# A change to a kernel

A Trainium2 kernel in Tile. Each change is traced through the code before it is run; then its result is given, and at the end why.

## The inputs

From the reference program:

~~~python
kernel_name = 'mk_seq_preln_d1_jaxref_r8_09df77'
_drawn_inputs = setup_inputs
def setup_inputs(seed: int=0):
    np.random.seed(seed)
    _w = jnp.asarray
    def _L0_attn_setup():
        import jax, jax.numpy as jnp
        import numpy as np
        HIDDEN = 512
        HEADS = 32
        D_K = HIDDEN // HEADS
        key = jax.random.key(seed)
        ks = jax.random.split(key, 5)
        scale = 1.0 / np.sqrt(HIDDEN)
        x = jax.random.normal(ks[0], (2, 256, HIDDEN), dtype=jnp.float32)
        w_q = jax.random.uniform(ks[1], (HIDDEN, HIDDEN), jnp.float32, -scale, scale)
        w_k = jax.random.uniform(ks[2], (HIDDEN, HIDDEN), jnp.float32, -scale, scale)
        w_v = jax.random.uniform(ks[3], (HIDDEN, HIDDEN), jnp.float32, -scale, scale)
        w_o = jax.random.uniform(ks[4], (HIDDEN, HIDDEN), jnp.float32, -scale, scale)
        return {'x': x, 'w_q': w_q, 'w_k': w_k, 'w_v': w_v, 'w_o': w_o}
    _L0_attn_in = _L0_attn_setup()
    def _L0_ffn_setup():
        import jax, jax.numpy as jnp
        import numpy as np
        import math
        SQRT7 = math.sqrt(7.0)
        EPS = 1e-05
        def int4_quant(x):
            beta = jnp.mean(jnp.abs(x), axis=-1, keepdims=True)
            x_q = jnp.clip(jnp.round(x * SQRT7 / (beta + EPS)), -8, 7)
            return x_q * (beta * SQRT7) / SQRT7
        def int8_quant(x):
            gamma = jnp.max(jnp.abs(x), axis=-1, keepdims=True)
            x_q = jnp.clip(jnp.round(x * 127.0 / (gamma + EPS)), -128, 127)
            return x_q * gamma / 127.0
        def bitlinear(x, w, scale):
            w_mean = jnp.mean(jnp.abs(w))
            w_q = jnp.clip(jnp.round(w / (w_mean + EPS)), -1.0, 1.0)
            w_eff = w_q * w_mean * scale
            return jnp.einsum('...i,oi->...o', x, w_eff)
        key = jax.random.key(seed)
        ks = jax.random.split(key, 4)
        H, I = (512, 1376)
        B, S = (2, 256)
        x = jax.random.normal(ks[0], (B, S, H), dtype=jnp.float32)
        w_gate = jax.random.uniform(ks[1], (I, H), jnp.float32, -1.0, 1.0) / np.sqrt(H)
        w_up = jax.random.uniform(ks[2], (I, H), jnp.float32, -1.0, 1.0) / np.sqrt(H)
        w_down = jax.random.uniform(ks[3], (H, I), jnp.float32, -1.0, 1.0) / np.sqrt(I)
        ones = jnp.ones((1,), jnp.float32)
        return {'x': x, 'w_gate': w_gate, 'w_up': w_up, 'w_down': w_down, 's_gate': ones, 's_up': ones, 's_down': ones}
    _L0_ffn_in = _L0_ffn_setup()
    _d = {'L0_attn_x': _L0_attn_in['x'], 'L0_attn_w_q': _L0_attn_in['w_q'], 'L0_attn_w_k': _L0_attn_in['w_k'], 'L0_attn_w_v': _L0_attn_in['w_v'], 'L0_attn_w_o': _L0_attn_in['w_o'], 'L0_ffn_w_gate': _L0_ffn_in['w_gate'], 'L0_ffn_w_up': _L0_ffn_in['w_up'], 'L0_ffn_w_down': _L0_ffn_in['w_down'], 'L0_ffn_s_gate': _L0_ffn_in['s_gate'], 'L0_ffn_s_up': _L0_ffn_in['s_up'], 'L0_ffn_s_down': _L0_ffn_in['s_down']}
    _x0 = _d['L0_attn_x']
    _d['L0_attn_x'] = jax.random.normal(jax.random.fold_in(jax.random.key(seed), 1), (2, 1024, 512), dtype=_x0.dtype)
    del _x0
    return _d
def setup_inputs(seed=0):
    import zlib
    import numpy as np
    out = dict(_drawn_inputs(seed))
    spreads = {}
    factors = {}
    for name, (base, spread) in spreads.items():
        noise = np.random.default_rng([zlib.crc32(name.encode()), seed]).standard_normal(out[name].shape)
        drawn = base * np.exp(spread * noise) if base else spread * noise
        out[name] = jnp.asarray(drawn.astype(out[name].dtype))
    for name, factor in factors.items():
        out[name] = (out[name] * factor).astype(out[name].dtype)
    return out
~~~

## The kernel

This version passes the check below.

~~~python
import math
from collections import deque
from contextlib import ExitStack
import concourse.bass as bass
import concourse.tile as tile
from concourse import mybir
from concourse._compat import with_exitstack
from concourse.masks import make_identity
F32 = mybir.dt.float32
F32R = mybir.dt.float32r
BF16 = mybir.dt.bfloat16
FP8 = mybir.dt.float8e4
I32 = mybir.dt.int32
AF = mybir.ActivationFunctionType
ALU = mybir.AluOpType
AX = mybir.AxisListType
PSUM = bass.MemoryType.PSUM
DRAM = bass.MemoryType.DRAM
P = 128
SQRT7 = math.sqrt(7.0)
EPS = 1e-5
MAGIC = 1.5 * 2.0**23
RSQRT_SEED = 0x5F3759DF
SWAP16 = list(range(16, 32)) + list(range(16))
class Fillers:
    def __init__(self):
        self.now = 0
        self.front, self.waiting, self.back = [], deque(), []
        self.done = set()
        self.scores = 0
        self.held = []
        self.kind = "o"
    @staticmethod
    def task(name, gen, after=()):
        return {"name": name, "gen": gen, "after": set(after), "wake": 0, "take": False, "kind": "", "short": False}
    def add(self, name, gen, after=(), back=False):
        (self.back if back else self.waiting).append(self.task(name, gen, after))
    def _bank(self):
        self.held = [x for x in self.held if x[1] is None or x[1] > self.now]
        kinds = [k for k, _ in self.held]
        if "o" not in kinds:
            return "o"
        return "s" if kinds.count("s") < self.scores else ""
    def _ready(self, task):
        if task["wake"] > self.now or not task["after"] <= self.done:
            return False
        return not task["take"] or self._bank()
    def _step(self, task, where):
        if task["take"]:
            task["take"] = False
            task["kind"] = self.kind = self._bank()
            self.held.append((task["kind"], None))
        try:
            what = next(task["gen"])
        except StopIteration:
            where.remove(task)
            self.done.add(task["name"])
            return 0.0
        if what[0] == "pe":
            return what[1]
        if what[0] == "gap":
            task["wake"] = self.now + what[1]
        elif what[0] == "take":
            task["take"] = True
            task["short"] = len(what) > 1
        else:
            task["short"] = False
            self.held.remove((task["kind"], None))
            self.held.append((task["kind"], self.now + 1))
        return 0.0
    def _fill(self, width):
        while self.waiting and len(self.front) < width:
            self.front.append(self.waiting.popleft())
    def run(self, budget, width=5, short=False):
        for task in list(self.back):
            if self._ready(task):
                self._step(task, self.back)
        self._fill(width)
        while budget > 0:
            task = next((t for t in self.front if self._ready(t) and t["short"] >= short), None)
            if task is None:
                break
            budget -= self._step(task, self.front)
            self._fill(width)
        self.now += 1
        return budget
    def turn(self):
        for task in list(self.back):
            if self._ready(task):
                self._step(task, self.back)
        self._fill(6)
        for task in list(self.front):
            while task in self.front and self._ready(task):
                if self._step(task, self.front):
                    break
        self.now += 1
    def ensure(self, *names):
        while not set(names) <= self.done:
            before = self.now
            self.run(1e9)
            assert self.now - before < 2 and self.now < 1e5, names
@with_exitstack
def kernel_body(
    ctx: ExitStack,
    tc: tile.TileContext,
    x: bass.AP,
    wqT: bass.AP,
    wkT: bass.AP,
    wvT: bass.AP,
    woT: bass.AP,
    wgT: bass.AP,
    wuT: bass.AP,
    wdT: bass.AP,
    s_gate: bass.AP,
    s_up: bass.AP,
    s_down: bass.AP,
    out: bass.AP,
):
    nc = tc.nc
    ctx.enter_context(tc.manual_schedule())
    B, S, H = x.shape
    I = wgT.shape[1]
    NT = S // P
    KC = H // P
    NG = H // P
    QB = 512
    NQ = S // QB
    TQ = QB // P
    FC = (I + P - 1) // P
    SCALE = 0.25
    LEAD = 2
    const = ctx.enter_context(tc.tile_pool(name="const", bufs=1))
    sb = ctx.enter_context(tc.tile_pool(name="sb", bufs=1))
    sp = ctx.enter_context(tc.tile_pool(name="sp", bufs=3))
    dram = ctx.enter_context(tc.tile_pool(name="dram", bufs=1, space=DRAM))
    ps_s = ctx.enter_context(tc.tile_pool(name="ps_s", bufs=3, space=PSUM))
    ps_a = ctx.enter_context(tc.tile_pool(name="ps_a", bufs=1, space=PSUM))
    ps_o = ctx.enter_context(tc.tile_pool(name="ps_o", bufs=1, space=PSUM))
    fill = Fillers()
    eye = sb.tile([P, 512], F32, tag="tmp", name="eye", bufs=3)[:, :P]
    make_identity(nc, eye)
    identb = const.tile([P, P], BF16, name="identb")
    nc.vector.tensor_copy(identb, eye)
    identr = const.tile([P, P], F32R, name="identr")
    nc.vector.tensor_copy(identr, eye)
    ident = identr.bitcast(F32)
    onesr = const.tile([P, P], F32R, name="onesr")
    nc.vector.memset(eye, 1.0)
    nc.vector.tensor_copy(onesr, eye)
    ones = onesr.bitcast(F32)
    lowrow = const.tile([P, 1], F32, name="lowrow")
    nc.vector.memset(lowrow, -1.0)
    for i in range(4):
        nc.vector.memset(lowrow[32 * i : 32 * i + 16, :], 0.0)
    second = const.tile([P, 1], I32, name="second")
    nc.vector.memset(second, 1)
    for i in range(4):
        nc.vector.memset(second[32 * i : 32 * i + 16, :], 0)
    negmagic = const.tile([P, 1], F32, name="negmagic")
    nc.vector.memset(negmagic, -MAGIC)
    mcols = [const.tile([P, TQ, P], F32R, name=f"mcols{k}") for k in range(2)]
    vst = [const.tile([P, 2, 4, 4, 32], F32, name=f"vst{k}") for k in range(1)]
    for m in mcols:
        nc.gpsimd.memset(m.bitcast(F32), 0.0)
    for v in vst:
        for s in range(2):
            nc.gpsimd.memset(v[:, s, :, :, 16 * (1 - s) : 16 * (1 - s) + 16], 1.0)
    s_sb = []
    wscale = [const.tile([P, 1], F32, name=f"wscale{m}") for m in range(3)]
    wg = const.tile([P, KC, I], FP8, name="wg")
    wu = const.tile([P, KC, I], FP8, name="wu")
    wd = const.tile([P, FC, H], FP8, name="wd")
    def wide(name):
        return sb.tile([P, 512], F32, tag="wide", name=name, bufs=6)
    def scores_psum(name):
        return ps_s.tile([P, 2, QB], F32, tag="s", name=name)
    def spare(name, dtype=F32, cols=512):
        if fill.kind == "s":
            return ps_s.tile([P, 2 * cols], dtype, tag="s", name=name)[:, :cols]
        return ps_o.tile([P, cols], dtype, tag="o", name=name)
    def inverse_root(dst, var, k, name):
        a = sp.tile([P, k], F32, tag="ra", name=f"ra_{name}")
        t = sp.tile([P, k], F32, tag="rt", name=f"rt_{name}")
        y = sp.tile([P, k], F32, tag="ry", name=f"ry_{name}")
        nc.vector.tensor_scalar(a, var, EPS, None, ALU.add)
        nc.vector.tensor_scalar(
            t.bitcast(I32), a.bitcast(I32), 1, None, ALU.logical_shift_right
        )
        nc.vector.tensor_scalar(
            y.bitcast(I32), t.bitcast(I32), -1, RSQRT_SEED, ALU.mult, ALU.add
        )
        for i in range(3):
            nc.vector.tensor_tensor(t, y, y, ALU.mult)
            nc.vector.scalar_tensor_tensor(t, t, -0.5, a, ALU.mult, ALU.mult)
            nc.vector.scalar_tensor_tensor(dst if i == 2 else y, t, 1.5, y, ALU.add, ALU.mult)
    xnT = {}
    def norm_inputs(b, half, fast):
        if half == 0:
            xnT[b] = sb.tile([P, KC, S], F32, tag="xnT", name=f"xnT{b}")
        tiles = range(4 * half, 4 * half + 4)
        xs = {}
        for t in tiles:
            xs[t] = wide(f"x_{b}_{t}")
            nc.sync.dma_start(xs[t], x[b, t * P : (t + 1) * P, :])
        yield ("gap", 4)
        mv = sp.tile([P, 4, 2], F32, tag="mv1", name=f"mv1_{b}_{half}")
        for i, t in enumerate(tiles):
            st = sp.tile([P, 6], F32, tag="bn", name=f"bn1_{b}_{t}")
            nc.vector.bn_stats(st, xs[t])
            nc.vector.bn_aggr(mv[:, i, :], st)
            yield ("gap", 1)
        r = sp.tile([P, 4], F32, tag="rstd1", name=f"rstd1_{b}_{half}")
        inverse_root(r, mv[:, :, 1], 4, f"1_{b}_{half}")
        yield ("gap", 0)
        for i, t in enumerate(tiles):
            xn = sb.tile([P, H], F32, tag="tmp", name=f"xn_{b}_{t}", bufs=3)
            (nc.vector if fast else nc.gpsimd).tensor_scalar(
                xn, xs[t], mv[:, i, 0:1], r[:, i : i + 1], ALU.subtract, ALU.mult
            )
            yield ("gap", 2)
            yield ("take",)
            ps = spare(f"psx_{b}_{t}")
            for c in range(KC):
                nc.tensor.transpose(ps[:, c * P : (c + 1) * P], xn[:, c * P : (c + 1) * P], ident)
            nc.scalar.copy(
                xnT[b][:, :, t * P : (t + 1) * P], ps.rearrange("p (c t) -> p c t", c=KC)
            )
            yield ("pe", 700.0)
            yield ("give",)
    qD = {
        (b, g, h): dram.tile([2, 8 * 32, QB], F32, name=f"qD_{b}_{g}_{h}")
        for b in range(B)
        for g in range(NG)
        for h in range(NQ)
    }
    kD = {(b, g): dram.tile([8 * 32, S], F32, name=f"kD_{b}_{g}") for b in range(B) for g in range(NG)}
    vD = {
        (b, g, s): dram.tile([P, NT, P], F32, name=f"vD_{b}_{g}_{s}")
        for b in range(B)
        for g in range(NG)
        for s in range(2)
    }
    wt = {}
    def proj_weights(ap, g, name):
        w = sb.tile([P, KC, P], F32, tag="w", name=name, bufs=4)
        nc.sync.dma_start(
            w, ap.rearrange("(c p) e -> p c e", p=P)[:, :, g * P : (g + 1) * P]
        )
        return w
    def project_qk(b, g, which, h):
        if which == 1 and h == 1:
            w = wt.pop((b, g))
        else:
            w = proj_weights((wqT, wkT)[which], g, f"w{'qk'[which]}_{b}_{g}_{h}")
            if which == 1:
                wt[b, g] = w
            yield ("gap", 4)
        yield ("take",)
        name = f"{'qk'[which]}_{b}_{g}_{h}"
        ps = spare(f"ps{name}")
        for c in range(KC):
            nc.tensor.matmul(
                ps, w[:, c, :], xnT[b][:, c, h * QB : (h + 1) * QB], start=(c == 0), stop=(c == KC - 1)
            )
            if c < KC - 1:
                yield ("pe", 860.0)
        hi = sb.tile([P, QB], F32R, tag="hi", name=f"hi_{name}", bufs=2)
        lo = sb.tile([P, QB], F32R, tag="lo", name=f"lo_{name}", bufs=2)
        full = sb.tile([P, QB], F32, tag="full", name=f"full_{name}", bufs=1)
        nc.scalar.copy(full, ps)
        nc.gpsimd.tensor_copy(hi, full)
        nc.gpsimd.tensor_tensor(lo, full, hi.bitcast(F32), ALU.subtract)
        yield ("pe", 860.0)
        yield ("give",)
        yield ("gap", 3)
        for l, part in enumerate((hi, lo)):
            if which == 0:
                dst = qD[b, g, h][l].rearrange("(e a d) q -> a e d q", a=2, d=16)
                for a in range(2):
                    nc.sync.dma_start(dst[a], part.bitcast(F32))
            else:
                dst = kD[b, g].rearrange("(e l d) q -> l e d q", l=2, d=16)[l]
                nc.sync.dma_start(dst[:, :, h * QB : (h + 1) * QB], part.bitcast(F32))
            yield ("gap", 1)
    def doubled(w, s, name):
        d = sb.tile([P, 2, QB], F32, tag="e", name=name, bufs=4)[:, 0, :]
        d = d.rearrange("p (c r a d) -> p c r a d", c=KC, r=4, a=2)
        src = w.rearrange("p c (r s d) -> p c r s d", s=2, d=16)[:, :, :, s, :]
        for a in range(2):
            nc.gpsimd.tensor_copy(d[:, :, :, a, :], src)
        return d.rearrange("p c r a d -> p c (r a d)")
    def first_qk(n, which, h, w):
        b, hq, g, s = steps[n]
        name = f"{'qk'[which]}1_{n}_{h}"
        ps = spare(f"ps{name}")
        for c in range(KC):
            nc.tensor.matmul(
                ps, w[:, c, :], xnT[b][:, c, h * QB : (h + 1) * QB], start=(c == 0), stop=(c == KC - 1)
            )
        if which == 0:
            qst[n] = [sb.tile([P, QB], F32R, tag="qst", name=f"qst_{n}_{l}", bufs=6) for l in range(2)]
            nc.scalar.copy(qst[n][0], ps)
            nc.vector.tensor_tensor(qst[n][1], ps, qst[n][0].bitcast(F32), ALU.subtract)
            return
        if h == 0:
            kst[n] = sb.tile([P, S], F32R, tag="kst", name=f"kst_{n}", bufs=3)
        hi = sb.tile([P, QB], F32R, tag="hi", name=f"hi_{name}", bufs=2)
        nc.scalar.copy(hi, ps)
        nc.vector.scalar_tensor_tensor(
            kst[n][:, h * QB : (h + 1) * QB], hi.bitcast(F32), lowrow, ps, ALU.mult, ALU.add
        )
    def step_k(n):
        b, _, g, s = steps[n]
        return kD[b, g].rearrange("(r s e) q -> s r e q", r=4, s=2)[s]
    def project_v(b, g, half):
        w = proj_weights(wvT, g, f"wv_{b}_{g}_{half}")
        yield ("gap", 4)
        yield ("take",)
        ps = spare(f"psv_{b}_{g}_{half}")
        for i in range(4):
            t = 4 * half + i
            for c in range(KC):
                nc.tensor.matmul(
                    ps[:, i * P : (i + 1) * P],
                    xnT[b][:, c, t * P : (t + 1) * P],
                    w[:, c, :],
                    start=(c == 0),
                    stop=(c == KC - 1),
                )
            if i < 3:
                yield ("pe", 940.0)
        v = vst[0]
        src = ps.rearrange("p (t r s d) -> p t r s d", t=4, r=4, s=2)
        for s in range(2):
            nc.scalar.copy(v[:, s, :, :, 16 * s : 16 * s + 16], src[:, :, :, s, :])
        for s in range(2):
            nc.scalar.dma_start(
                vD[b, g, s][:, 4 * half : 4 * half + 4, :],
                v[:, s].rearrange("p t r e -> p t (r e)"),
            )
        yield ("pe", 940.0)
        yield ("give",)
    steps = [
        (b, h, g, s) for b in range(B) for h in range(NQ) for g in range(NG) for s in range(2)
    ]
    kst, qst, vt = {}, {}, {}
    pm, mrow = {}, {}
    def load_k(n):
        kst[n] = sb.tile([P, S], F32R, tag="kst", name=f"kst_{n}", bufs=3)
        nc.sync.dma_start(kst[n].bitcast(F32), step_k(n))
    def load_q(n):
        b, h, g, s = steps[n]
        qst[n] = []
        for l in range(2):
            q = sb.tile([P, QB], F32R, tag="qst", name=f"qst_{n}_{l}", bufs=6)
            rows = qD[b, g, h][l].rearrange("(r s e) q -> s r e q", r=4, s=2)[s]
            nc.sync.dma_start(q.bitcast(F32), rows)
            qst[n].append(q)
    def load_v(n):
        b, h, g, s = steps[n]
        vt[n] = sb.tile([P, NT, 4, 32], F32, tag="v", name=f"v_{n}", bufs=2)
        nc.sync.dma_start(vt[n].rearrange("p t r e -> p (t r e)"), vD[b, g, s].rearrange("p t e -> p (t e)"))
    def max_scores(n, i):
        kh, t = divmod(i, TQ)
        if i == 0:
            pm[n] = sp.tile([P, TQ, 2, 4], F32, tag="pm", name=f"pm_{n}")
        ps = [scores_psum(f"psm_{n}_{i}_{j}") for j in range(2)]
        for l in range(2):
            for r in range(4):
                rows = slice(32 * r, 32 * r + 32)
                nc.tensor.matmul(
                    ps[r // 2][:, r % 2, :],
                    qst[n][l][rows, t * P : (t + 1) * P],
                    kst[n][rows, kh * QB : (kh + 1) * QB],
                    start=(l == 0),
                    stop=(l == 1),
                )
        for j in range(2):
            nc.vector.tensor_reduce(
                pm[n][:, t, kh, 2 * j : 2 * j + 2], ps[j], AX.X, ALU.max, negate=True
            )
    def max_parts(n):
        m = sp.tile([P, TQ, 4], F32, tag="m", name=f"m_{n}")
        p = pm.pop(n)
        nc.vector.tensor_tensor(m, p[:, :, 0, :], p[:, :, 1, :], ALU.min)
        cols = mcols[n % 2].rearrange("p t (r c) -> p t r c", r=4)
        nc.vector.tensor_copy(cols[:, :, :, 0], m)
        nc.vector.tensor_tensor(cols[:, :, :, 1], m, cols[:, :, :, 0].bitcast(F32), ALU.subtract)
    def max_rows(n):
        yield ("take", "short")
        ps = spare(f"psn_{n}")
        for t in range(TQ):
            nc.tensor.matmul(
                ps[:, t * P : (t + 1) * P], mcols[n % 2][:, t, :], identr, start=True, stop=True
            )
        mrow[n] = sb.tile([P, QB], F32R, tag="mrow", name=f"mrow_{n}", bufs=2)
        nc.scalar.copy(mrow[n], ps)
        yield ("pe", 700.0)
        yield ("give",)
    probs = {}
    def exp_scores(n, i):
        ps = [scores_psum(f"pse_{n}_{i}_{j}") for j in range(2)]
        for l in range(3):
            for r in range(4):
                rows = slice(32 * r, 32 * r + 32)
                if l < 2:
                    left, right = kst[n][rows, i * P : (i + 1) * P], qst[n][l][rows, :]
                else:
                    rows = slice(32 * r, 32 * r + 2)
                    left, right = onesr[rows, :], mrow[n][rows, :]
                nc.tensor.matmul(
                    ps[r // 2][:, r % 2, :], left, right, start=(l == 0), stop=(l == 2)
                )
        probs[n, i] = []
        for j in range(2):
            e = sb.tile([P, 2, QB], F32, tag="e", name=f"e_{n}_{i}_{j}", bufs=4)
            nc.scalar.activation(e, ps[j], AF.Exp, scale=SCALE)
            probs[n, i].append(e)
    acc, po, OT = {}, {}, {}
    def weigh_values(n, i):
        if i == 0:
            acc[n] = ps_a.tile([P, QB], F32, tag="a", name=f"pso_{n}")
        e = probs.pop((n, i))
        for r in range(4):
            nc.tensor.matmul(
                acc[n][32 * r : 32 * r + 32, :],
                vt[n][:, i, r, :],
                e[r // 2][:, r % 2, :],
                start=(i == 0),
                stop=(i == NT - 1),
            )
        if i == NT - 1:
            po[n] = sb.tile([P, QB], F32, tag="po", name=f"po_{n}", bufs=3)
            nc.scalar.copy(po[n], acc[n])
    def normalise(n):
        b, h, g, _ = steps[n]
        p0, p1 = po.pop(n - 1), po.pop(n)
        dD = dram.tile([4, 2, QB], F32, name=f"dD_{n}")
        rD = dram.tile([4, 2, QB], F32, name=f"rD_{n}")
        yield ("gap", 3)
        for s, p in enumerate((p0, p1)):
            nc.sync.dma_start(dD[:, s, :], p[16 * (1 - s) :: 32, :])
        yield ("gap", 3)
        k = 8 * QB // P
        den = sp.tile([P, k], F32, tag="den", name=f"den_{n}", bufs=2)
        nc.sync.dma_start(den, bass.AP(dD.tensor, dD.offset, [[k, P], [1, k]]))
        yield ("gap", 4)
        nc.vector.copy_predicated(p0, second.to_broadcast([P, QB]), p1)
        nc.vector.reciprocal(den, den)
        yield ("gap", 2)
        nc.sync.dma_start(bass.AP(rD.tensor, rD.offset, [[k, P], [1, k]]), den)
        yield ("gap", 3)
        rden = sb.tile([P, QB], F32, tag="rden", name=f"rden_{n}", bufs=1)
        nc.sync.dma_start(
            rden, bass.AP(rD.tensor, rD.offset, [[QB, 8], [0, 16], [1, QB]])
        )
        yield ("gap", 4)
        OT[b, h, g] = sb.tile([P, QB], F32, tag="OT", name=f"OT_{b}_{h}_{g}", bufs=5)
        nc.gpsimd.tensor_tensor(OT[b, h, g], p0, rden, ALU.mult)
    def normalise_last(n):
        b, h, g, _ = steps[n]
        p0, p1 = po.pop(n - 1), po.pop(n)
        den = sb.tile([P, QB], F32, tag="rden", name=f"den_{n}", bufs=1)
        nc.scalar.copy(den, acc.pop(n))
        ot = sb.tile([P, QB], F32, tag="OT", name=f"OT_{b}_{h}_{g}", bufs=5)
        for i in range(TQ):
            cols = slice(i * P, (i + 1) * P)
            nc.vector.copy_predicated(den[:, cols], second.to_broadcast([P, P]), p0[:, cols])
            nc.vector.copy_predicated(p0[:, cols], second.to_broadcast([P, P]), p1[:, cols])
            nc.vector.stream_shuffle(den[:, cols], den[:, cols], SWAP16)
            nc.vector.reciprocal(den[:, cols], den[:, cols])
            nc.vector.tensor_tensor(ot[:, cols], p0[:, cols], den[:, cols], ALU.mult)
        OT[b, h, g] = ot
    wo = []
    def load_wo():
        for g in range(NG):
            t = const.tile([P, H], F32, name=f"wo{g}")
            nc.sync.dma_start(t, woT[g * P : (g + 1) * P, :])
            wo.append(t)
        yield ("gap", 1)
    mats = (
        [
            (ap, [(c, n, P, min(512, I - n)) for c in range(KC) for n in range(0, I, 512)])
            for ap in (wgT, wuT)
        ]
        + [(wdT, [(c, 0, min(P, I - c * P), H) for c in range(FC)])]
    )
    wsum, whalf = {}, {}
    def load_raw(engine, m, i, name):
        ap, parts = mats[m]
        c, n, rows, cols = parts[i]
        t = sb.tile([P, 512], F32, tag=name, name=f"{name}{m}_{c}_{n}", bufs=2)
        engine.dma_start(t[:rows, :cols], ap[c * P : c * P + rows, n : n + cols])
        return t
    def weight_sums():
        for m in range(3):
            wsum[m] = const.tile([P, 12], F32, name=f"wsum{m}")
            nc.gpsimd.memset(wsum[m], 0.0)
        todo = [(m, i) for m in range(3) for i in range(len(mats[m][1]))]
        raw = deque()
        for k in range(len(todo) + 1):
            if k < len(todo):
                raw.append(load_raw(nc.scalar, *todo[k], "raw"))
            if k >= 1:
                m, i = todo[k - 1]
                c, n, rows, cols = mats[m][1][i]
                junk = sb.tile([P, 512], BF16, tag="junk", name=f"junk{m}_{i}", bufs=1)
                nc.scalar.activation(
                    junk[:rows, :cols],
                    raw.popleft()[:rows, :cols],
                    AF.Abs,
                    accum_out=wsum[m][:rows, i : i + 1],
                )
            yield ("gap", 2)
    def weight_means():
        tot = sp.tile([P, 3], F32, tag="wtot", name="wtot")
        for m in range(3):
            nc.vector.tensor_reduce(tot[:, m : m + 1], wsum[m], AX.X, ALU.add)
        yield ("take", "short")
        ps = spare("pswm")
        nc.tensor.matmul(ps[:, 0:3], ones, tot, start=True, stop=True)
        mean = sp.tile([P, 3], F32, tag="wmean", name="wmean")
        nc.vector.tensor_scalar(mean, ps[:, 0:3], 1.0 / (I * H), None, ALU.mult)
        yield ("pe", 200.0)
        yield ("give",)
        for m in range(3):
            nc.vector.tensor_tensor(wscale[m], mean[:, m : m + 1], s_sb[m], ALU.mult)
        h = const.tile([P, 3, 2], F32, name="whalf")
        nc.vector.tensor_scalar(h[:, :, 0], mean, EPS, 0.5, ALU.add, ALU.mult)
        nc.vector.tensor_scalar(h[:, :, 1], h[:, :, 0], -1.0, None, ALU.mult)
        whalf[0] = h
    def weight_quant(m):
        h = whalf[0]
        raw = {}
        parts = mats[m][1]
        raw[0] = load_raw(nc.gpsimd, m, 0, "raws")
        yield ("gap", 2)
        for i, (c, n, rows, cols) in enumerate(parts):
            if i + 1 < len(parts):
                raw[i + 1] = load_raw(nc.gpsimd, m, i + 1, "raws")
            w = raw.pop(i)[:rows, :cols]
            low = sb.tile([P, 512], BF16, tag="low", name=f"low{m}_{i}", bufs=1)[:rows, :cols]
            high = sb.tile([P, 512], BF16, tag="high", name=f"high{m}_{i}", bufs=1)[:rows, :cols]
            nc.gpsimd.tensor_scalar(low, w, h[:rows, m, 1:2], None, ALU.is_lt)
            nc.gpsimd.tensor_scalar(high, w, h[:rows, m, 0:1], None, ALU.is_gt)
            nc.gpsimd.tensor_tensor(
                (wg, wu, wd)[m][:rows, c, n : n + cols], high, low, ALU.subtract, saturate=False
            )
            yield ("gap", 4)
    x2, stat = {}, {}
    def output_proj(b, h, tiles):
        k = f"{b}_{h}_{tiles[0]}"
        w = len(tiles)
        xr = {}
        def residual(i):
            t = h * TQ + i
            xr[i] = wide(f"xr_{b}_{t}")
            nc.sync.dma_start(xr[i], x[b, t * P : (t + 1) * P, :])
        residual(tiles[0])
        mv = sp.tile([P, TQ, 2], F32, tag="mv2", name=f"mv2_{k}", bufs=2)[:, :w, :]
        for j, i in enumerate(tiles):
            if j + 1 < w:
                residual(tiles[j + 1])
            yield ("take",)
            ps = spare(f"psy_{b}_{h}_{i}")
            for g in range(NG):
                while (b, h, g) not in OT:
                    yield ("gap", 1)
                nc.tensor.matmul(
                    ps,
                    OT[b, h, g][:, i * P : (i + 1) * P],
                    wo[g],
                    start=(g == 0),
                    stop=(g == NG - 1),
                )
                if g < NG - 1:
                    yield ("pe", 860.0)
            x2[b, h, i] = sb.tile([P, H], F32, tag="x2", name=f"x2_{b}_{h}_{i}", bufs=6)
            nc.vector.tensor_tensor(x2[b, h, i], ps, xr.pop(i), ALU.add)
            yield ("pe", 860.0)
            yield ("give",)
            st = sp.tile([P, 6], F32, tag="bn", name=f"bn2_{b}_{h}_{i}")
            nc.vector.bn_stats(st, x2[b, h, i])
            nc.vector.bn_aggr(mv[:, j, :], st)
        r, neg, dev, beta, a, c3, cg = (
            sp.tile([P, TQ], F32, tag=tag, name=f"{tag}_{k}", bufs=2)[:, :w]
            for tag in ("rstd2", "neg", "dev", "beta", "a4", "c3", "cg")
        )
        inverse_root(r, mv[:, :, 1], w, f"2_{k}")
        nc.vector.tensor_scalar(neg, mv[:, :, 0], -1.0, None, ALU.mult)
        yield ("gap", 1)
        for j, i in enumerate(tiles):
            junk = sb.tile([P, 512], BF16, tag="junk", name=f"junkx_{b}_{h}_{i}", bufs=1)
            nc.scalar.activation(
                junk, x2[b, h, i], AF.Abs, bias=neg[:, j : j + 1], accum_out=dev[:, j : j + 1]
            )
        yield ("gap", 1)
        nc.vector.scalar_tensor_tensor(beta, dev, 1.0 / H, r, ALU.mult, ALU.mult)
        nc.vector.tensor_scalar(a, beta, EPS, None, ALU.add)
        nc.vector.reciprocal(a, a)
        nc.vector.scalar_tensor_tensor(a, a, SQRT7, r, ALU.mult, ALU.mult)
        nc.vector.tensor_scalar(cg, beta, wscale[0], None, ALU.mult)
        nc.vector.tensor_tensor(cg, cg, cg, ALU.mult)
        nc.vector.scalar_tensor_tensor(c3, beta, wscale[1], cg, ALU.mult, ALU.mult)
        for j, i in enumerate(tiles):
            stat[b, h, i] = (mv[:, j, 0:1], a[:, j : j + 1], c3[:, j : j + 1])
    chunks = [(n, min(512, I - n)) for n in range(0, I, 512)]
    def ffn(b, h, i, last):
        k = f"{b}_{h}_{i}"
        t = h * TQ + i
        order = (b * NQ + h) * TQ + i
        def behind(what, by):
            while order >= by and f"{what}_{order - by}" not in fill.done:
                yield ("gap", 1)
        yield from behind("half", 2)
        mean, a, c3 = stat[b, h, i]
        xt = x2.pop((b, h, i))
        xn = sb.tile([P, H], F32, tag="tmp", name=f"xn2_{k}", bufs=3)
        if last:
            nc.vector.tensor_scalar(xn, xt, mean, a, ALU.subtract, ALU.mult)
        else:
            nc.gpsimd.tensor_scalar(xn, xt, mean, a, ALU.subtract, ALU.mult)
            yield ("gap", 2)
        nc.vector.tensor_scalar(xn, xn, -8.0, 7.0, ALU.max, ALU.min)
        xq = sb.tile([P, H], BF16, tag="xq", name=f"xq_{k}", bufs=1)
        nc.vector.tensor_scalar(xq, xn, MAGIC, -MAGIC, ALU.add, ALU.add)
        yield ("take", "short")
        ps = spare(f"psxq_{k}", BF16, 1024)
        for c in range(KC):
            nc.tensor.transpose(ps[:, c * P : (c + 1) * P], xq[:, c * P : (c + 1) * P], identb)
        xqT = sb.tile([P, KC, P], BF16, tag="xqT", name=f"xqT_{k}", bufs=2)
        nc.scalar.copy(xqT.rearrange("p c t -> p (c t)"), ps[:, : KC * P])
        yield ("pe", 300.0)
        yield ("give",)
        yield ("gap", 1)
        inter = sb.tile([P, I], F32, tag="inter", name=f"inter_{k}", bufs=2)
        g2 = {}
        def product(name, w, n, size):
            ps = spare(name)[:, :size]
            for c in range(KC):
                nc.tensor.matmul(
                    ps, xqT[:, c, :], w[:, c, n : n + size], start=(c == 0), stop=(c == KC - 1)
                )
            return ps
        def gate(j):
            n, size = chunks[j]
            yield ("take",)
            ps = product(f"pg_{k}_{n}", wg, n, size)
            g2[j] = sb.tile([P, 512], F32, tag="g2", name=f"g2_{k}_{n}", bufs=2)[:, :size]
            nc.scalar.activation(g2[j], ps, AF.Relu)
            if last:
                nc.scalar.activation(g2[j], g2[j], AF.Square)
            else:
                nc.gpsimd.tensor_tensor(g2[j], g2[j], g2[j], ALU.mult)
            yield ("pe", 900.0)
            yield ("give",)
        def up(j):
            n, size = chunks[j]
            yield ("take",)
            ps = product(f"pu_{k}_{n}", wu, n, size)
            nc.vector.tensor_tensor(inter[:, n : n + size], ps, g2.pop(j), ALU.mult)
            yield ("pe", 900.0)
            yield ("give",)
        for f, j in ((gate, 0), (gate, 1), (up, 0), (gate, 2), (up, 1), (up, 2)):
            yield from f(j)
        gm, d, f, cd = (
            sp.tile([P, 1], F32, tag=s, name=f"{s}_{k}", bufs=2) for s in ("gm", "d8", "f8", "cd")
        )
        nc.vector.tensor_reduce(gm, inter, AX.X, ALU.max, apply_absolute_value=True)
        nc.vector.tensor_scalar(gm, gm, c3, None, ALU.mult)
        nc.vector.tensor_scalar(d, gm, EPS, None, ALU.add)
        nc.vector.reciprocal(d, d)
        nc.vector.tensor_scalar(f, d, 127.0, c3, ALU.mult, ALU.mult)
        nc.vector.tensor_scalar(cd, gm, 1.0 / 127.0, wscale[2], ALU.mult, ALU.mult)
        nc.vector.tensor_scalar(inter, inter, f, MAGIC, ALU.mult, ALU.add)
        yield ("gap", 1)
        iq = sb.tile([P, I], BF16, tag="iq", name=f"iq_{k}", bufs=2)
        nc.scalar.activation(iq, inter, AF.Identity, bias=negmagic)
        fill.done.add(f"half_{order}")
        yield ("gap", 1)
        yield from behind("out", 1)
        iqT = sb.tile([P, FC, P], BF16, tag="iqT", name=f"iqT_{k}", bufs=1)
        for first, last in ((0, 8), (8, FC)):
            yield ("take", "short")
            ps = spare(f"psiq_{k}_{first}", BF16, 1024)
            for c in range(first, last):
                rows = min(P, I - c * P)
                nc.tensor.transpose(
                    ps[:rows, (c - first) * P : (c - first + 1) * P], iq[:, c * P : c * P + rows], identb
                )
            full = min(last, I // P)
            nc.scalar.copy(
                iqT[:, first:full, :].rearrange("p c t -> p (c t)"), ps[:, : (full - first) * P]
            )
            if full < last:
                rows = I - full * P
                nc.scalar.copy(iqT[:rows, full, :], ps[:rows, (full - first) * P : (last - first) * P])
            yield ("pe", 90.0 * (last - first))
            yield ("give",)
        yield ("gap", 1)
        yield ("take",)
        py = spare(f"py_{k}")
        for c in range(FC):
            rows = min(P, I - c * P)
            nc.tensor.matmul(
                py, iqT[:rows, c, :], wd[:rows, c, :], start=(c == 0), stop=(c == FC - 1)
            )
            if c in (3, 7):
                yield ("pe", 900.0)
        fill.done.add(f"out_{order}")
        y = sb.tile([P, H], F32, tag="tmp", name=f"y_{k}", bufs=3)
        nc.vector.scalar_tensor_tensor(y, py, cd, xt, ALU.mult, ALU.add)
        yield ("pe", 700.0)
        yield ("give",)
        yield ("gap", 2)
        nc.sync.dma_start(out[b, t * P : (t + 1) * P, :], y)
    def now(gen):
        for _ in gen:
            pass
    firsts = [norm_inputs(0, half, True) for half in range(2)]
    for gen in firsts:
        next(gen)
    wk1 = proj_weights(wkT, 0, "wk1")
    wq1 = proj_weights(wqT, 0, "wq1")
    for k, ap in enumerate((s_gate, s_up, s_down)):
        t = const.tile([P, 1], F32, name=f"scale{k}")
        nc.sync.dma_start(t, ap.partition_broadcast(P))
        s_sb.append(t)
    early = [project_v(0, 0, half) for half in range(2)]
    for gen in early:
        next(gen)
    w2 = {(s, k): doubled(w, s, f"w{'qk'[k]}2_{s}") for s in range(2) for k, w in ((1, wk1), (0, wq1))}
    for _ in range(5):
        next(firsts[0])
    fill.kind = "s"
    now(firsts[0])
    for _ in range(5):
        next(firsts[1])
    first_qk(0, 1, 0, w2[0, 1])
    first_qk(0, 0, 0, w2[0, 0])
    fill.kind = "o"
    def first(n, *which):
        for k, h in which:
            yield ("take",)
            first_qk(n, k, h, w2[n, k])
            yield ("pe", 3440.0)
            yield ("give",)
    def keep_keys():
        yield ("gap", 2)
        for n in range(2):
            nc.sync.dma_start(step_k(n), kst[n].bitcast(F32))
    fill.add("ln_0_1", firsts[1])
    fill.add("first_0", first(0, (1, 1)), ["ln_0_1"])
    fill.add("first_1", first(1, (1, 0), (0, 0), (1, 1)), ["first_0"])
    for half in range(2):
        fill.add(f"v_0_0_{half}", early[half], ["ln_0_1"])
    fill.add("k_0_0_1", keep_keys(), ["first_1"])
    fill.done |= {"ln_0_0", "k_0_0_0", "q_0_0_0"}
    for b in range(B):
        if b:
            need = [f"{k}_{b - 1}_{g}_{j}" for g in range(NG) for k in "qv" for j in range(2)]
            for half in range(2):
                fill.add(f"ln_{b}_{half}", norm_inputs(b, half, False), need if half == 0 else [f"ln_{b}_0"])
        have = [f"ln_{b}_{half}" for half in range(2)]
        for g in range(NG):
            if b or g:
                fill.add(f"k_{b}_{g}_0", project_qk(b, g, 1, 0), have)
                fill.add(f"k_{b}_{g}_1", project_qk(b, g, 1, 1), have + [f"k_{b}_{g}_0"])
                fill.add(f"q_{b}_{g}_0", project_qk(b, g, 0, 0), have)
                for half in range(2):
                    fill.add(f"v_{b}_{g}_{half}", project_v(b, g, half), have)
        for g in range(NG):
            fill.add(f"q_{b}_{g}_1", project_qk(b, g, 0, 1), have)
    LE = NT + LEAD
    NSTEP = len(steps)
    fill.add("sums", weight_sums(), ["first_1"], back=True)
    fill.add("wo", load_wo(), ["sums"], back=True)
    fill.add("means", weight_means(), ["sums"], back=True)
    for m in range(3):
        fill.add(f"quant{m}", weight_quant(m), [f"quant{m - 1}"] if m else ["means"], back=True)
    ffns = deque()
    for b in range(B):
        for h in range(NQ):
            last = b == B - 1 and h == NQ - 1
            ready = [f"norm_{b}_{h}_{g}" for g in range(NG - last)] + ["wo"]
            groups = ((0, 1), (2, 3)) if last else (tuple(range(TQ)),)
            for tiles in groups:
                name = f"out_{b}_{h}_{tiles[0]}"
                ffns.append((name, lambda b=b, h=h, tiles=tiles: output_proj(b, h, tiles), ready))
            for tiles in groups:
                for i in tiles:
                    prev = [f"half_{(b * NQ + h) * TQ + i - 1}"] if i and not last else []
                    ffns.append(
                        (
                            f"ffn_{b}_{h}_{i}",
                            lambda b=b, h=h, i=i, last=last: ffn(b, h, i, last),
                            prev + [f"out_{b}_{h}_{tiles[0]}", "quant0", "quant1", "quant2"],
                        )
                    )
    def feed():
        if ffns and set(ffns[0][2]) <= fill.done:
            name, gen, after = ffns.popleft()
            if name.startswith("out"):
                fill.front.insert(0, fill.task(name, gen(), after))
            else:
                fill.waiting.appendleft(fill.task(name, gen(), after))
    SHARE = 1700.0
    left = 0.0
    for T in range(LE + NT * NSTEP + 1):
        ne, ie = divmod(T - LE, NT)
        nm, im = divmod(T, NT)
        nw, iw = divmod(T - LE - 1, NT)
        fill.scores = int(T < LE - 1 or T >= NT * NSTEP)
        if (T + 5) % NT == 0 and 1 < (T + 5) // NT < NSTEP:
            n = (T + 5) // NT
            b, h, g, s = steps[n]
            fill.ensure(f"k_{b}_{g}_0", f"k_{b}_{g}_1", f"q_{b}_{g}_{h}")
            load_k(n)
            load_q(n)
        if (T - 8) % NT == 0 and 0 <= (T - 8) // NT < NSTEP:
            n = (T - 8) // NT
            b, h, g, s = steps[n]
            fill.ensure(f"v_{b}_{g}_0", f"v_{b}_{g}_1")
            load_v(n)
        if T in (TQ, NT):
            fill.ensure(f"first_{T // NT}")
        if im == 0 and 0 < nm <= NSTEP:
            max_parts(nm - 1)
            fill.front.insert(0, fill.task(f"m_{nm - 1}", max_rows(nm - 1)))
        if ie == 0 and 0 <= ne < NSTEP:
            fill.ensure(f"m_{ne}")
        if 0 <= ne < NSTEP:
            exp_scores(ne, ie)
        if 0 <= nw < NSTEP:
            weigh_values(nw, iw)
            if iw == NT - 1 and nw % 2 and nw < NSTEP - 1:
                b, h, g, _ = steps[nw]
                fill.add(f"norm_{b}_{h}_{g}", normalise(nw), back=True)
        feed()
        fill.run(100.0, short=True)
        if nm < NSTEP:
            max_scores(nm, im)
        left = fill.run(min(SHARE + left, SHARE))
    fill.scores = 3
    normalise_last(NSTEP - 1)
    while ffns or fill.front or fill.waiting or fill.back:
        while ffns and set(ffns[0][2]) <= fill.done:
            name, gen, after = ffns.popleft()
            fill.add(name, gen(), after)
        fill.turn()
def kernel(
    L0_attn_x,
    L0_attn_w_q,
    L0_attn_w_k,
    L0_attn_w_v,
    L0_attn_w_o,
    L0_ffn_w_gate,
    L0_ffn_w_up,
    L0_ffn_w_down,
    L0_ffn_s_gate,
    L0_ffn_s_up,
    L0_ffn_s_down,
):
    import numpy as np
    import concourse.bacc as bacc
    from concourse.bass_utils import run_bass_kernel_spmd
    given = {
        "x": L0_attn_x,
        "wqT": np.asarray(L0_attn_w_q).T,
        "wkT": np.asarray(L0_attn_w_k).T,
        "wvT": np.asarray(L0_attn_w_v).T,
        "woT": np.asarray(L0_attn_w_o).T,
        "wgT": np.asarray(L0_ffn_w_gate).T,
        "wuT": np.asarray(L0_ffn_w_up).T,
        "wdT": np.asarray(L0_ffn_w_down).T,
        "s_gate": L0_ffn_s_gate,
        "s_up": L0_ffn_s_up,
        "s_down": L0_ffn_s_down,
    }
    nc = bacc.Bacc("TRN2", target_bir_lowering=False, num_devices=1)
    arrays, args = {}, []
    for name, a in given.items():
        a = np.ascontiguousarray(a)
        arrays[f"in_{name}"] = a
        args.append(
            nc.dram_tensor(f"in_{name}", a.shape, mybir.dt.from_np(a.dtype), kind="ExternalInput").ap()
        )
    shape = arrays["in_x"].shape
    args.append(nc.dram_tensor("out", shape, F32, kind="ExternalOutput").ap())
    with tile.TileContext(nc) as tc:
        kernel_body(tc, *args)
    r = run_bass_kernel_spmd(nc, [arrays], core_ids=[0])
    return r.results[0]["out"]
~~~

## The check

Each version is built for the chip and then run in the instruction-level simulator with its race detector on. The run must end, and the outputs must be finite and agree with the reference within bounds. A version can fail by a data race, a semaphore race, a deadlock, NaN or inf, wrong values, a read of memory that it has not written, or a refusal by the build. The simulator fills memory that was never written with NaN and refuses most reads of bytes that still belong to an earlier tile. Tile gives a tile its slot at its first write; tiles of one tag take their slots in the order in which the code first writes them, while other ready work may be reordered; a deadlock over slots is found when the kernel is built. The race detector takes semaphore waits and drains, with what follows from them, as order. Queue order serves between TensorE's matmuls and transposes, except in the row-tile case below; on another engine it does not order a compute instruction's write after an earlier compute instruction's read, whatever the distance. It also counts as data races, when nothing orders them, two engines on one PSUM bank and 32-partition quadrant, reads included; two matmuls from different row tiles of one tiling mode into one bank and quadrant; and two Pool instructions in which different Q7 cores both read or both write the same 16 partitions, the cores being counted from each operand's start partition. A wait on an engine's compute instruction covers its earlier compute instructions. Most reads of SBUF or PSUM bytes last written under another tensor's name are refused, padding included.

## Change 1, to the kernel above

~~~diff
--- before.py
+++ after.py
@@ -225,8 +225,8 @@
             nc.scalar.copy(
                 xnT[b][:, :, t * P : (t + 1) * P], ps.rearrange("p (c t) -> p c t", c=KC)
             )
+            yield ("give",)
             yield ("pe", 700.0)
-            yield ("give",)
     qD = {
         (b, g, h): dram.tile([2, 8 * 32, QB], F32, name=f"qD_{b}_{g}_{h}")
         for b in range(B)
@@ -270,8 +270,8 @@
         nc.scalar.copy(full, ps)
         nc.gpsimd.tensor_copy(hi, full)
         nc.gpsimd.tensor_tensor(lo, full, hi.bitcast(F32), ALU.subtract)
+        yield ("give",)
         yield ("pe", 860.0)
-        yield ("give",)
         yield ("gap", 3)
         for l, part in enumerate((hi, lo)):
             if which == 0:
@@ -338,8 +338,8 @@
                 vD[b, g, s][:, 4 * half : 4 * half + 4, :],
                 v[:, s].rearrange("p t r e -> p t (r e)"),
             )
+        yield ("give",)
         yield ("pe", 940.0)
-        yield ("give",)
     steps = [
         (b, h, g, s) for b in range(B) for h in range(NQ) for g in range(NG) for s in range(2)
     ]
@@ -395,8 +395,8 @@
             )
         mrow[n] = sb.tile([P, QB], F32R, tag="mrow", name=f"mrow_{n}", bufs=2)
         nc.scalar.copy(mrow[n], ps)
+        yield ("give",)
         yield ("pe", 700.0)
-        yield ("give",)
     probs = {}
     def exp_scores(n, i):
         ps = [scores_psum(f"pse_{n}_{i}_{j}") for j in range(2)]
@@ -511,7 +511,7 @@
                     AF.Abs,
                     accum_out=wsum[m][:rows, i : i + 1],
                 )
-            yield ("gap", 2)
+            yield ("gap", 1)
     def weight_means():
         tot = sp.tile([P, 3], F32, tag="wtot", name="wtot")
         for m in range(3):
@@ -521,8 +521,8 @@
         nc.tensor.matmul(ps[:, 0:3], ones, tot, start=True, stop=True)
         mean = sp.tile([P, 3], F32, tag="wmean", name="wmean")
         nc.vector.tensor_scalar(mean, ps[:, 0:3], 1.0 / (I * H), None, ALU.mult)
+        yield ("give",)
         yield ("pe", 200.0)
-        yield ("give",)
         for m in range(3):
             nc.vector.tensor_tensor(wscale[m], mean[:, m : m + 1], s_sb[m], ALU.mult)
         h = const.tile([P, 3, 2], F32, name="whalf")
@@ -546,7 +546,7 @@
             nc.gpsimd.tensor_tensor(
                 (wg, wu, wd)[m][:rows, c, n : n + cols], high, low, ALU.subtract, saturate=False
             )
-            yield ("gap", 4)
+            yield ("gap", 2)
     x2, stat = {}, {}
     def output_proj(b, h, tiles):
         k = f"{b}_{h}_{tiles[0]}"
@@ -557,7 +557,7 @@
             xr[i] = wide(f"xr_{b}_{t}")
             nc.sync.dma_start(xr[i], x[b, t * P : (t + 1) * P, :])
         residual(tiles[0])
-        mv = sp.tile([P, TQ, 2], F32, tag="mv2", name=f"mv2_{k}", bufs=2)[:, :w, :]
+        mv = sp.tile([P, TQ, 2], F32, tag="mv2", name=f"mv2_{k}", bufs=3)[:, :w, :]
         for j, i in enumerate(tiles):
             if j + 1 < w:
                 residual(tiles[j + 1])
@@ -577,13 +577,13 @@
                     yield ("pe", 860.0)
             x2[b, h, i] = sb.tile([P, H], F32, tag="x2", name=f"x2_{b}_{h}_{i}", bufs=6)
             nc.vector.tensor_tensor(x2[b, h, i], ps, xr.pop(i), ALU.add)
+            yield ("give",)
             yield ("pe", 860.0)
-            yield ("give",)
             st = sp.tile([P, 6], F32, tag="bn", name=f"bn2_{b}_{h}_{i}")
             nc.vector.bn_stats(st, x2[b, h, i])
             nc.vector.bn_aggr(mv[:, j, :], st)
         r, neg, dev, beta, a, c3, cg = (
-            sp.tile([P, TQ], F32, tag=tag, name=f"{tag}_{k}", bufs=2)[:, :w]
+            sp.tile([P, TQ], F32, tag=tag, name=f"{tag}_{k}", bufs=3)[:, :w]
             for tag in ("rstd2", "neg", "dev", "beta", "a4", "c3", "cg")
         )
         inverse_root(r, mv[:, :, 1], w, f"2_{k}")
@@ -630,8 +630,8 @@
             nc.tensor.transpose(ps[:, c * P : (c + 1) * P], xq[:, c * P : (c + 1) * P], identb)
         xqT = sb.tile([P, KC, P], BF16, tag="xqT", name=f"xqT_{k}", bufs=2)
         nc.scalar.copy(xqT.rearrange("p c t -> p (c t)"), ps[:, : KC * P])
+        yield ("give",)
         yield ("pe", 300.0)
-        yield ("give",)
         yield ("gap", 1)
         inter = sb.tile([P, I], F32, tag="inter", name=f"inter_{k}", bufs=2)
         g2 = {}
@@ -652,19 +652,19 @@
                 nc.scalar.activation(g2[j], g2[j], AF.Square)
             else:
                 nc.gpsimd.tensor_tensor(g2[j], g2[j], g2[j], ALU.mult)
+            yield ("give",)
             yield ("pe", 900.0)
-            yield ("give",)
         def up(j):
             n, size = chunks[j]
             yield ("take",)
             ps = product(f"pu_{k}_{n}", wu, n, size)
             nc.vector.tensor_tensor(inter[:, n : n + size], ps, g2.pop(j), ALU.mult)
+            yield ("give",)
             yield ("pe", 900.0)
-            yield ("give",)
         for f, j in ((gate, 0), (gate, 1), (up, 0), (gate, 2), (up, 1), (up, 2)):
             yield from f(j)
         gm, d, f, cd = (
-            sp.tile([P, 1], F32, tag=s, name=f"{s}_{k}", bufs=2) for s in ("gm", "d8", "f8", "cd")
+            sp.tile([P, 1], F32, tag=s, name=f"{s}_{k}", bufs=4) for s in ("gm", "d8", "f8", "cd")
         )
         nc.vector.tensor_reduce(gm, inter, AX.X, ALU.max, apply_absolute_value=True)
         nc.vector.tensor_scalar(gm, gm, c3, None, ALU.mult)
@@ -695,8 +695,8 @@
             if full < last:
                 rows = I - full * P
                 nc.scalar.copy(iqT[:rows, full, :], ps[:rows, (full - first) * P : (last - first) * P])
+            yield ("give",)
             yield ("pe", 90.0 * (last - first))
-            yield ("give",)
         yield ("gap", 1)
         yield ("take",)
         py = spare(f"py_{k}")
@@ -710,8 +710,8 @@
         fill.done.add(f"out_{order}")
         y = sb.tile([P, H], F32, tag="tmp", name=f"y_{k}", bufs=3)
         nc.vector.scalar_tensor_tensor(y, py, cd, xt, ALU.mult, ALU.add)
+        yield ("give",)
         yield ("pe", 700.0)
-        yield ("give",)
         yield ("gap", 2)
         nc.sync.dma_start(out[b, t * P : (t + 1) * P, :], y)
     def now(gen):
@@ -743,8 +743,8 @@
         for k, h in which:
             yield ("take",)
             first_qk(n, k, h, w2[n, k])
+            yield ("give",)
             yield ("pe", 3440.0)
-            yield ("give",)
     def keep_keys():
         yield ("gap", 2)
         for n in range(2):
~~~

### Trace

1. Hunks in order.
 - `norm_inputs`, `project_qk`, `project_v`, `max_rows`: `("give",)` moves ahead of the trailing `("pe", …)`. This touches the `held` list behind tags "o" and "s".
 - `weight_sums`: gap 2 becomes 1 (raw, junk).
 - `weight_means`: give/pe swapped.
 - `weight_quant`: gap 4 becomes 2 (raws, low, high).
 - `output_proj`: mv2 and seven statistic tags go from 2 to 3 bufs; give/pe swapped.
 - `ffn`: swaps after xqT, gate, up, iqT and y; gm, d8, f8 and cd go from 2 to 4.
 - `first`: give/pe swapped.

2. Is any PSUM tile still used after its give? The last uses are the xnT copy, `nc.scalar.copy(full, ps)`, the vst copies, the mrow copy, the mean `tensor_scalar`, the x2 add, the xqT copy, the Relu, the up multiply, both iqT copies and y's `scalar_tensor_tensor`. Each is issued before the moved line. `first_qk` ends before its give. The next tile of the slot is therefore written later in program order, and Tile inserts the wait.

3. Is the `held` bookkeeping sound? Give removes `(kind, None)` and adds `(kind, now + 1)`. In the tasks that `_step` runs, `kind` changes only at a take, and `spare` runs in the same resume as that take. Formerly an exhausted pe budget delayed give to the next main run. Each T makes two runs, so `now` rises by 2: emission at m gave at m+2 and freed at m+3; the new code frees at m+1. Another holder cannot enter before that.

4. Slots of ps_s: `fill.scores = int(...)` allows one s holder beside the two score tiles, 3 of bufs=3. At the tail `fill.scores = 3` comes when no score tile is issued. Banks: 6 + 1 + 1 = 8.

5. Earlier banks bring tasks closer together. Can three projections hold lo (bufs=2)? The tight stretch is q_b_0_1 to q_b_3_1. The budget of 1700 passes two steps of 860.
 - A emits at iteration 0; its gap 3 is taken at iteration 1, hi goes out at 3, lo at 4.
 - B takes at 1 and emits at 2. C takes at 3 and emits at 4.
 - A stands ahead of C in `front`, and `next(...)` picks the first ready task, so A's lo DMA is issued first. If A's emission is the first step of its run, lo goes out at 3.
 This holds by one position only.

6. Does `ensure` with budget 1e9 break that count? For m_n, `fill.front.insert(0, …)` gives max_rows the next bank, so it separates projections. By the early ensure at T=11, k_0_1_0 emits first, q_0_1_0 next and k_0_1_1 last. By then k_0_1_0's lo is out. q_0_2_0 loads weights with `("gap", 4)` and comes after k_0_1_1's lo. Later ensures find their names done sooner than before.

7. Weight slots ("w", bufs=4): front width 5 contains a k pair sharing one tile, or qk tasks lingering after emission with their tile already read. Banks arriving sooner shorten the part that holds w; the lingering is unchanged. An inserted output task adds no w, and `_fill` waits until fewer than 5 remain.

8. Other tags. xq (1): within a normal block the next ffn waits for the previous half; in the tail banks free earlier, so a holder waits less. iqT (1) is closed by `behind("out", 1)`. wide: after the opening loads, four for ln plus two residuals, 6. Tag tmp: y waits gap 2, while the next y needs three more takes. OT and x2 drain sooner.

9. Shorter gaps: raw has k+1 loaded before k is read, two live, bufs=2; raws likewise. junk, low and high are consumed inside one resume. wg, wu and wd are read only after "quant0".."quant2", and wscale is written sooner. The back task takes the bank in a run where it is free.

10. Space, bytes per partition, 32-byte padding. const: 34304 + 512 = 34816. sb: the tags from tmp to iqT add to 174976. sp before: 2368. Sum 212160. Growth: eight tags × 32 = 256 and four tags × 2 × 32 = 256, giving 212672. The Trainium skill's SBUF page states 224 − 16 = 208 KiB, 212992. It fits with less than 320 bytes left.

11. Short runs: give clears `short` before the pe charge, so the 100 budget stays unspent, yet the bank is held for that `now`. The loop ends when no short task is ready.

12. Weighing: no use follows a give, no value changes, and extra buffers only relax waits. The riskiest access is the third lo write in step 5, closed by the front-first pick `next((t for t in self.front if …` ; second is the narrow space margin. The forecast is a pass.

Verdict before the run: it passes the check (chance of passing: 84 in 100).

### Result

The version passed the check. It also gave the right result on a Trainium2 chip.

## Why change 1 passed

A near version deadlocked:

~~~text
DeadlockException: Deadlock detected!
Tile c3_1_1_0_12861 (needed by I-12915, InstTensorScalarPtr from kernel.py::604) is waiting for a slot of tag 'c3' of pool 'sp' (bufs=2); all of that tag's slots are held by c3_1_0_0_10608, c3_1_1_2_12835.
If the tiles on a line above must be live at the same time, raise bufs= for their tag or give some of them another tag.
  line 890, in kernel: with tile.TileContext(nc) as tc:
~~~

From that version to this one:

~~~diff
--- before.py
+++ after.py
@@ -558,5 +558,5 @@
             nc.sync.dma_start(xr[i], x[b, t * P : (t + 1) * P, :])
         residual(tiles[0])
-        mv = sp.tile([P, TQ, 2], F32, tag="mv2", name=f"mv2_{k}", bufs=2)[:, :w, :]
+        mv = sp.tile([P, TQ, 2], F32, tag="mv2", name=f"mv2_{k}", bufs=3)[:, :w, :]
         for j, i in enumerate(tiles):
             if j + 1 < w:
@@ -584,5 +584,5 @@
             nc.vector.bn_aggr(mv[:, j, :], st)
         r, neg, dev, beta, a, c3, cg = (
-            sp.tile([P, TQ], F32, tag=tag, name=f"{tag}_{k}", bufs=2)[:, :w]
+            sp.tile([P, TQ], F32, tag=tag, name=f"{tag}_{k}", bufs=3)[:, :w]
             for tag in ("rstd2", "neg", "dev", "beta", "a4", "c3", "cg")
         )
@@ -665,5 +665,5 @@
             yield from f(j)
         gm, d, f, cd = (
-            sp.tile([P, 1], F32, tag=s, name=f"{s}_{k}", bufs=2) for s in ("gm", "d8", "f8", "cd")
+            sp.tile([P, 1], F32, tag=s, name=f"{s}_{k}", bufs=4) for s in ("gm", "d8", "f8", "cd")
         )
         nc.vector.tensor_reduce(gm, inter, AX.X, ALU.max, apply_absolute_value=True)
~~~

Tile's rule decides it, and the message shows it: a tile waits for a slot until the last access of an earlier holder. If only an access issued behind the waiting write on the same engine can free a slot, the build deadlocks, since `tc.manual_schedule()` fixes each engine's order.

`ffns` pairs the last block's two groups, and `feed` puts each with `fill.front.insert(0, …)`, so group 2 can overtake group 0. Meanwhile `ffn` of block 1_0 reads `c3` late, at `nc.vector.tensor_scalar(gm, gm, c3, None, ALU.mult)` and in `f`. Three c3 tiles can be live: `c3_1_0_0`, `c3_1_1_2` and `c3_1_1_0`. The near version had bufs=2, and its message names exactly these three. Here `tag=tag, name=f"{tag}_{k}", bufs=3` gives each a slot.

A fourth cannot be live. `out_1_1_0` is fed only after `ffn_1_0_3` is popped, which needs `half_10`. The `prev` chain and `behind("half", 2)` then imply `half_7`, marked after the last c3 read of block 0_1.

The kernel before the change had bufs=2 too. Likely its later gives and different pacing let the last reader of `c3_1_0_0` be issued before the third write; no line there enforces that.

The trace in hindsight. The forecast was right, but the trace did not reach the real risk. Step 8 lists other tags and never follows c3 or the other statistic tags. Step 12's "extra buffers only relax waits" is true but does not ask which buffer was needed, and it ranks the third lo write as riskiest instead. The sums recount: const 34816, sb 174976, sp 2368, growth 512, total 212672, narrowly under the limit of about 212,800. The result settles the doubts over lo slots and space for this build; the third lo write as a near miss is not run.

To carry over. When a change to pacing lets cooperative tasks run closer together, count for each tag passed from one task to another how many tiles can be live, following the latest reader and any front insertion that reverses task order. Treat a bufs increase in the same change as a hint about which tag to count.
